# Moving the FFN weight quantisation (absolute sums, scale, rounding, bf16 ternary weights) from after the self-attention loop into that loop, and reordering the FFN prologue

A Trainium2 kernel in raw Bass, reviewed for correctness before it was run.

## The reference

~~~python
import numpy as np
import jax
import jax.numpy as jnp
def _softmax(x, axis=-1):
    return jax.nn.softmax(x, axis=axis)
def _gelu(x):
    return jax.nn.gelu(x, approximate=True)
def _silu(x):
    return jax.nn.silu(x)
def _sigmoid(x):
    return jax.nn.sigmoid(x)
def _layernorm(x, axis=-1, eps=1e-05):
    m = jnp.mean(x, axis=axis, keepdims=True)
    v = jnp.var(x, axis=axis, keepdims=True)
    return (x - m) / jnp.sqrt(v + eps)
def _scatter_add(tgt, idx, src, axis=0):
    return tgt.at[idx].add(src)
def _segment_sum(src, seg, n):
    return jax.ops.segment_sum(src, seg, n)
kernel_name = 'mk_perceiver_d1_seqx_r4_3a2d67'
def setup_inputs(seed: int=0):
    np.random.seed(seed)
    _w = jnp.asarray
    def _rec_inputs():
        import jax
        import jax.numpy as jnp
        _rk = jax.random.key(seed)
        x = -0.0002928 + 1 * jax.random.normal(jax.random.fold_in(_rk, 1), (64, 64, 256), jnp.float32)
        _lenS = 64 - jax.random.randint(jax.random.fold_in(_rk, 7), (64,), 0, max(1, 64 // 4) + 1, jnp.int32)
        _lenS2 = 256 - jax.random.randint(jax.random.fold_in(_rk, 8), (64,), 0, max(1, 256 // 4) + 1, jnp.int32)
        _ctx_1024P = jax.random.normal(jax.random.fold_in(_rk, 11), (64, 16, 256), jnp.float32)
        _ctx_1024c = jax.random.dirichlet(jax.random.fold_in(_rk, 511), 0.3 * jnp.ones((16,), jnp.float32), (64, 256))
        _ctx_1024t = jnp.einsum('bsk,bkd->bsd', _ctx_1024c, _ctx_1024P)
        _ctx_1024t = _ctx_1024t * jax.lax.rsqrt(jnp.mean(jnp.square(_ctx_1024t)) + 1e-12) * 0.953939
        ctx_1024 = -1.39393e-06 + 0.999914 * (_ctx_1024t + 0.3 * jax.random.normal(jax.random.fold_in(_rk, 611), (64, 256, 256), jnp.float32))
        return (x, ctx_1024)
    x, ctx_1024 = _rec_inputs()
    def _L0_xattn_setup():
        import jax, jax.numpy as jnp
        import numpy as np
        D_MODEL = 256
        N_HEADS = 16
        D_KEYS = D_MODEL // N_HEADS
        key = jax.random.key(seed)
        ks = jax.random.split(key, 11)
        B, L, S = (2, 512, 512)
        inp = {'queries': jax.random.normal(ks[0], (B, L, D_MODEL), dtype=jnp.float32), 'keys': jax.random.normal(ks[1], (B, S, D_MODEL), dtype=jnp.float32), 'values': jax.random.normal(ks[2], (B, S, D_MODEL), dtype=jnp.float32), 'Wq': jax.random.normal(ks[3], (D_MODEL, D_MODEL), dtype=jnp.float32) / np.sqrt(D_MODEL), 'bq': jax.random.normal(ks[4], (D_MODEL,), dtype=jnp.float32) / np.sqrt(D_MODEL), 'Wk': jax.random.normal(ks[5], (D_MODEL, D_MODEL), dtype=jnp.float32) / np.sqrt(D_MODEL), 'bk': jax.random.normal(ks[6], (D_MODEL,), dtype=jnp.float32) / np.sqrt(D_MODEL), 'Wv': jax.random.normal(ks[7], (D_MODEL, D_MODEL), dtype=jnp.float32) / np.sqrt(D_MODEL), 'bv': jax.random.normal(ks[8], (D_MODEL,), dtype=jnp.float32) / np.sqrt(D_MODEL), 'Wo': jax.random.normal(ks[9], (D_MODEL, D_MODEL), dtype=jnp.float32) / np.sqrt(D_MODEL), 'bo': jax.random.normal(ks[10], (D_MODEL,), dtype=jnp.float32) / np.sqrt(D_MODEL)}
        return inp
    _L0_xattn_all = _L0_xattn_setup()
    _L0_xattn_in = {k: v for k, v in _L0_xattn_all.items() if k in ('Wq', 'bq', 'Wk', 'bk', 'Wv', 'bv', 'Wo', 'bo')}
    del _L0_xattn_all
    def _L0_attn_setup():
        import jax, jax.numpy as jnp
        import numpy as np
        D_MODEL = 256
        N_HEADS = 16
        D_HEAD = D_MODEL // N_HEADS
        key = jax.random.key(seed)
        ks = jax.random.split(key, 5)
        s = 0.02
        return {'x': jax.random.normal(ks[0], (4, 512, D_MODEL), dtype=jnp.float32), 'w_qkv': jax.random.normal(ks[1], (D_MODEL, 3 * D_MODEL), dtype=jnp.float32) * s, 'b_qkv': jnp.zeros((3 * D_MODEL,), dtype=jnp.float32), 'w_out': jax.random.normal(ks[2], (D_MODEL, D_MODEL), dtype=jnp.float32) * s, 'b_out': jnp.zeros((D_MODEL,), dtype=jnp.float32)}
    _L0_attn_all = _L0_attn_setup()
    _L0_attn_in = {k: v for k, v in _L0_attn_all.items() if k in ('w_qkv', 'b_qkv', 'w_out', 'b_out')}
    del _L0_attn_all
    def _L0_ffn_setup():
        import jax, jax.numpy as jnp
        import numpy as np
        HIDDEN = 256
        INNER = 1024
        def _weight_quant(w):
            scale = 1.0 / jnp.clip(jnp.mean(jnp.abs(w)), 1e-05)
            wq = jnp.clip(jnp.round(w * scale), -1.0, 1.0) / scale
            return w + jax.lax.stop_gradient(wq - w)
        def _act_quant(x):
            scale = 127.0 / jnp.clip(jnp.max(jnp.abs(x), axis=-1, keepdims=True), 1e-05)
            xq = jnp.clip(jnp.round(x * scale), -128.0, 127.0) / scale
            return x + jax.lax.stop_gradient(xq - x)
        def _bitlinear(x, w):
            return jnp.einsum('bsi,oi->bso', _act_quant(x), _weight_quant(w))
        key = jax.random.key(seed)
        k0, k1, k2, k3 = jax.random.split(key, 4)
        x = jax.random.normal(k0, (4, 512, HIDDEN), dtype=jnp.float32)
        w_gate = jax.random.normal(k1, (INNER, HIDDEN), dtype=jnp.float32) / np.sqrt(HIDDEN)
        w_up = jax.random.normal(k2, (INNER, HIDDEN), dtype=jnp.float32) / np.sqrt(HIDDEN)
        w_down = jax.random.normal(k3, (HIDDEN, INNER), dtype=jnp.float32) / np.sqrt(INNER)
        return {'x': x, 'w_gate': w_gate, 'w_up': w_up, 'w_down': w_down}
    _L0_ffn_all = _L0_ffn_setup()
    _L0_ffn_in = {k: v for k, v in _L0_ffn_all.items() if k in ('w_gate', 'w_up', 'w_down')}
    del _L0_ffn_all
    return {'x': x, 'ctx_1024': ctx_1024, 'L0_xattn_Wq': _L0_xattn_in['Wq'], 'L0_xattn_bq': _L0_xattn_in['bq'], 'L0_xattn_Wk': _L0_xattn_in['Wk'], 'L0_xattn_bk': _L0_xattn_in['bk'], 'L0_xattn_Wv': _L0_xattn_in['Wv'], 'L0_xattn_bv': _L0_xattn_in['bv'], 'L0_xattn_Wo': _L0_xattn_in['Wo'], 'L0_xattn_bo': _L0_xattn_in['bo'], 'L0_attn_w_qkv': _L0_attn_in['w_qkv'], 'L0_attn_b_qkv': _L0_attn_in['b_qkv'], 'L0_attn_w_out': _L0_attn_in['w_out'], 'L0_attn_b_out': _L0_attn_in['b_out'], 'L0_ffn_w_gate': _L0_ffn_in['w_gate'], 'L0_ffn_w_up': _L0_ffn_in['w_up'], 'L0_ffn_w_down': _L0_ffn_in['w_down']}
def reference(x, ctx_1024, L0_xattn_Wq, L0_xattn_bq, L0_xattn_Wk, L0_xattn_bk, L0_xattn_Wv, L0_xattn_bv, L0_xattn_Wo, L0_xattn_bo, L0_attn_w_qkv, L0_attn_b_qkv, L0_attn_w_out, L0_attn_b_out, L0_ffn_w_gate, L0_ffn_w_up, L0_ffn_w_down):
    import jax
    import jax.numpy as jnp
    def _L0_xattn_ref(queries, keys, values, Wq, bq, Wk, bk, Wv, bv, Wo, bo):
        import jax, jax.numpy as jnp
        import numpy as np
        D_MODEL = 256
        N_HEADS = 16
        D_KEYS = D_MODEL // N_HEADS
        B, L, _ = queries.shape
        S = keys.shape[1]
        H, E = (N_HEADS, D_KEYS)
        scale = E ** (-0.5)
        q = (queries @ Wq.T + bq).reshape(B, L, H, E)
        k = (keys @ Wk.T + bk).reshape(B, S, H, E)
        v = (values @ Wv.T + bv).reshape(B, S, H, E)
        scores = jnp.einsum('blhe,bshe->bhls', q, k)
        attn = jax.nn.softmax(scores * scale, axis=-1)
        out = jnp.einsum('bhls,bshe->blhe', attn, v).reshape(B, L, H * E)
        return out @ Wo.T + bo
    def _L0_attn_ref(x, w_qkv, b_qkv, w_out, b_out):
        import jax, jax.numpy as jnp
        import numpy as np
        D_MODEL = 256
        N_HEADS = 16
        D_HEAD = D_MODEL // N_HEADS
        B, T, C = x.shape
        qkv = x @ w_qkv + b_qkv
        q, k, v = jnp.split(qkv, 3, axis=-1)
        def heads(t):
            return t.reshape(B, T, N_HEADS, D_HEAD).transpose(0, 2, 1, 3)
        q, k, v = (heads(q), heads(k), heads(v))
        att = jnp.einsum('bhqd,bhkd->bhqk', q, k) / jnp.sqrt(jnp.float32(D_HEAD))
        causal = jnp.tril(jnp.ones((T, T), dtype=bool))
        att = jnp.where(causal, att, -jnp.inf)
        att = jax.nn.softmax(att, axis=-1)
        y = jnp.einsum('bhqk,bhkd->bhqd', att, v)
        y = y.transpose(0, 2, 1, 3).reshape(B, T, C)
        return y @ w_out + b_out
    def _L0_ffn_ref(x, w_gate, w_up, w_down):
        import jax, jax.numpy as jnp
        import numpy as np
        HIDDEN = 256
        INNER = 1024
        def _weight_quant(w):
            scale = 1.0 / jnp.clip(jnp.mean(jnp.abs(w)), 1e-05)
            wq = jnp.clip(jnp.round(w * scale), -1.0, 1.0) / scale
            return w + jax.lax.stop_gradient(wq - w)
        def _act_quant(x):
            scale = 127.0 / jnp.clip(jnp.max(jnp.abs(x), axis=-1, keepdims=True), 1e-05)
            xq = jnp.clip(jnp.round(x * scale), -128.0, 127.0) / scale
            return x + jax.lax.stop_gradient(xq - x)
        def _bitlinear(x, w):
            return jnp.einsum('bsi,oi->bso', _act_quant(x), _weight_quant(w))
        gate = jax.nn.silu(_bitlinear(x, w_gate))
        up = _bitlinear(x, w_up)
        return _bitlinear(gate * up, w_down)
    x = x + _L0_xattn_ref(_layernorm(x, axis=-1), ctx_1024, ctx_1024, L0_xattn_Wq, L0_xattn_bq, L0_xattn_Wk, L0_xattn_bk, L0_xattn_Wv, L0_xattn_bv, L0_xattn_Wo, L0_xattn_bo)
    x = x + _L0_attn_ref(_layernorm(x, axis=-1), L0_attn_w_qkv, L0_attn_b_qkv, L0_attn_w_out, L0_attn_b_out)
    x = x + _L0_ffn_ref(_layernorm(x, axis=-1), L0_ffn_w_gate, L0_ffn_w_up, L0_ffn_w_down)
    return x
_drawn_inputs = setup_inputs
def setup_inputs(seed=0):
    import zlib
    import numpy as np
    out = dict(_drawn_inputs(seed))
    spreads = {'L0_attn_b_qkv': (0.0, 0.287), 'L0_attn_b_out': (0.0, 0.1)}
    factors = {'L0_xattn_bq': 4.361, 'L0_xattn_bk': 8.0}
    for name, (base, spread) in spreads.items():
        noise = np.random.default_rng([zlib.crc32(name.encode()), seed]).standard_normal(out[name].shape)
        drawn = base * np.exp(spread * noise) if base else spread * noise
        out[name] = jnp.asarray(drawn.astype(out[name].dtype))
    for name, factor in factors.items():
        out[name] = (out[name] * factor).astype(out[name].dtype)
    return out
~~~

## The kernel before

This version passed the check below.

Parts that the change does not touch are left out, as marked.

~~~python
import concourse.bass as bass
from concourse import mybir
from contextlib import ExitStack
F32 = mybir.dt.float32
BF16 = mybir.dt.bfloat16
F32R = mybir.dt.float32r
ALU = mybir.AluOpType
ACT = mybir.ActivationFunctionType
AX = mybir.AxisListType
P = 128
L = 64
S = 256
D = 256
H = 16
E = D // H
KT = D // P
PAIRS = H // 2
INNER = 1024
IT = INNER // P
EPS = 1e-5
ROUND = 12582912.0
def block_kernel(nc, x, ctx_t, wq, bq, wk, bk, wv, bv, wo, bo, w_qkv, b_qk, b_v2, w_out, b_out,
                 w_gate, w_up, w_down, ident, q_mask, q_mask8, o_mask, i_mask, h_mask, causal, out):
    B = x.shape[0]
    NT = B * L // P
# ... lines 26 to 29 left out
    with ctx:
        def sb(name, shape, dt=F32):
            return ctx.enter_context(nc.sbuf_tensor(name, shape, dt))
        def sem(name):
            return ctx.enter_context(nc.semaphore(name))
        psum = ctx.enter_context(nc.psum_tensor("psum", [P, 8, 512], F32))
# ... lines 36 to 295 left out
        def dve_v(v, t, s):
            v.wait_ge(v_mm, t * 2 + s + 1)
            nc.vector.tensor_tensor(v_sb[s][:], v_ps, bv_sb[:].unsqueeze(1).to_broadcast([P, 2, D]),
                                    ALU.add).then_inc(v_ev, 1)
        def dve_k(v, t, s):
            b = t * 2 + s
# ... lines 302 to 319 left out
        def dve_inverse(v, t, s):
            b = t * 2 + s
            v.wait_ge(exp_done, b * 8 + 8)
            v.wait_ge(rm_done, b)
            nc.vector.reciprocal(rinv[:], rsum[:]).then_inc(inv_done, 1)
        def dve_o(v, t, s):
            b = t * 2 + s
            v.wait_ge(pv_mm, b + 1)
            v.wait_ge(r_ev, b + 1)
            v.wait_ge(o_ev, b)
            nc.vector.tensor_tensor(o_prod[:], o_ps, r_sb[:], ALU.mult).then_inc(op_done, 1)
            v.wait_ge(op_done, b + 1)
            nc.vector.tensor_tensor(oT[:, :, s * L:(s + 1) * L], o_prod[:, :, 0, :],
                                    o_prod[:, :, 1, :], ALU.add).then_inc(o_ev, 1)
        def dve_y(v, t):
            v.wait_ge(y_mm, t + 1)
            v.wait_ge(xb_done, t + 1)
            r = x_all[:, bass.ds(t, 1), :].rearrange("p a d -> p (a d)")
            nc.vector.tensor_tensor(r, y_ps, r, ALU.add).then_inc(y_ev, 1)
        def dve_max(v, t, s):
            b = t * 2 + s
            for g in range(4):
                v.wait_ge(s_mm, b * 4 + g + 1)
                nc.vector.tensor_reduce(nmax[:, 2 * g:2 * g + 2],
                                        sp[g].rearrange("p (u s) -> p u s", u=2), AX.X, ALU.max,
                                        negate=True).then_inc(max_done, 1)
        def act_xt(a, t):
            a.wait_ge(xt_mm, t + 1)
            nc.scalar.activation(xnT[:], xt_ps, ACT.Copy).then_inc(xt_ev, 1)
        def act_q(a, t):
            a.wait_ge(q_mm, t + 1)
            a.wait_ge(qbd_done, t * 4)
            a.wait_ge(ql_ev, t * 2)
            for m in range(KT):
                nc.scalar.activation(qh[:, m, :], q_ps[:, m, :], ACT.Identity,
                                     bias=bq_sb[:, m:m + 1]).then_inc(q_ev, 1)
        def act_c(a, t, s):
            a.wait_ge(c_in[s], (t + 1) * 16)
            if not isinstance(t, int) or t > 0:
                a.wait_ge(v_mm, t * 2 + s - 1)
                a.wait_ge(k_mm, t * 2 + s - 1)
            nc.scalar.activation(ch[s][:], c_sb[s][:], ACT.Copy).then_inc(ch_done, 1)
        def act_k(a, t, s):
            a.wait_ge(k_mm, t * 2 + s + 1)
            for m in range(KT):
                nc.scalar.activation(kh_sb[:, m, :], k_ps[:, m, :], ACT.Identity,
                                     bias=bk_sb[:, m:m + 1]).then_inc(k_ev, 1)
        def act_pt(a, t, s):
            b = t * 2 + s
            for g in (1, 3):
                a.wait_ge(t_mm, b * 4 + g + 1)
                nc.scalar.activation(probsT[:, 2 * g:2 * g + 2, :, :].rearrange("p a b c -> p (a b c)"),
                                     sp[g], ACT.Copy).then_inc(pt_act, 1)
        def act_r(a, t, s):
            b = t * 2 + s
            a.wait_ge(r_mm, b + 1)
            a.wait_ge(op_done, b)
            nc.scalar.activation(r_sb[:].rearrange("p m h q -> p m (h q)"), r_ps,
                                 ACT.Copy).then_inc(r_ev, 1)
        def act_exp(a, t, s, before=None):
            b = t * 2 + s
            a.wait_ge(inv_done, b)
            for g in range(4):
# ... lines 383 to 385 left out
                for u in range(2):
                    j = 2 * g + u
                    nc.scalar.activation(probs[:, j, :], sp[g][:, u * S:(u + 1) * S], ACT.Exp,
                                         bias=nmax[:, j:j + 1],
                                         accum_out=rsum[:, j:j + 1]).then_inc(exp_done, 1)
        def pool_rstd(p, t):
            p.wait_ge(stats_s[0], t * 3 + 3)
            p.wait_ge(xn_s[0], t)
            nc.gpsimd.tensor_tensor(rstd[:], vare[:], minus_half[:], ALU.pow).then_inc(rstd_s[0], 1)
        def pool_xb(p, t):
            p.wait_ge(x_in, (t + 1) * 16)
            nc.gpsimd.tensor_tensor(x_all[:, bass.ds(t, 1), :].rearrange("p a d -> p (a d)"),
                                    x_sb[:], bo_sb[:], ALU.add).then_inc(xb_done, 1)
        def pool_qbd(p, t, s):
            if not isinstance(t, int) or t > 0:
                p.wait_ge(s_mm, t * 8 + 4 * s - 4)
            for q, qb, ready in ((qh, qbh, q_ev), (ql, qbl, ql_ev)):
                p.wait_ge(ready, t * 2 + 2)
                nc.gpsimd.tensor_tensor(
                    qb[s][:], q[:, :, s * L:(s + 1) * L].bitcast(F32).unsqueeze(2)
                    .to_broadcast([P, KT, 4, L]),
                    qm_sb[:].unsqueeze(1).unsqueeze(3).to_broadcast([P, KT, 4, L]),
                    ALU.mult).then_inc(qbd_done, 1)
        def pool_c(p, t, s):
            p.wait_ge(ch_done, t * 2 + s + 1)
            nc.gpsimd.tensor_tensor(cl[s][:], c_sb[s][:], ch[s][:].bitcast(F32),
                                    ALU.subtract).then_inc(cl_done, 1)
        def pool_rm(p, t, s):
# ... lines 414 to 416 left out
            nc.gpsimd.tensor_tensor(rm[:].rearrange("p m (c e) -> p (m c) e", c=4),
                                    rinv[:].unsqueeze(2).to_broadcast([P, PAIRS, 2 * E]),
                                    hm_sb[:].unsqueeze(1).to_broadcast([P, PAIRS, 2 * E]),
                                    ALU.mult).then_inc(rm_done, 1)
        with nc.Block() as block:
            @block.sync
            def _(sp_):
# ... lines 424 to 430 left out
                for dst, src in SET3:
                    sp_.dma_start(dst, src).then_inc(w3_in, 16)
                with sp_.Fori(0, NT - 1) as t:
                    sp_.wait_ge(xn_done, t + 1)
# ... lines 435 to 443 left out
            def _(pe):
                pe.wait_ge(w1_in, 16 * len(SET1))
                pe.wait_ge(w_split, 4)
                pe_xt(pe, 0)
# ... lines 448 to 450 left out
                pe_scores(pe, 0, 0)
                def body(t, first, last):
                    pe_v(pe, t, 1)
                    pe_k(pe, t, 1)
# ... lines 455 to 477 left out
            def _(v):
                nc.vector.memset(minus_half[:], -0.5).then_inc(const_set, 1)
                nc.vector.memset(ones[:], 1.0).then_inc(const_set, 1)
                dve_stats(v, 0, x_sb[:], (x_in, 16))
                dve_xn(v, 0, x_sb[:], xt_mm)
                v.wait_ge(w1_in, 16 * len(SET1))
                for n, (w, h, l) in enumerate(((wk_sb, wkh, wkl), (wv_sb, wvh, wvl))):
                    nc.vector.tensor_copy(h[:], w[:]).then_inc(w_split, 1)
# ... lines 486 to 491 left out
                dve_max(v, 0, 0)
                def body(t, first, last):
                    if not first:
                        dve_o(v, t - 1, 1)
# ... lines 496 to 522 left out
            def _(a):
                act_c(a, 0, 0)
                act_c(a, 0, 1)
                a.wait_ge(w1_in, 16 * len(SET1))
                act_xt(a, 0)
                act_q(a, 0)
# ... lines 529 to 551 left out
            def _(p):
# ... lines 553 to 555 left out
                pool_c(p, 0, 1)
                p.wait_ge(w1_in, 16 * len(SET1))
                pool_xb(p, 0)
                pool_qbd(p, 0, 0)
# ... lines 560 to 564 left out
                    if not last:
                        pool_xb(p, t + 1)
                        pool_c(p, t + 1, 0)
                    pool_rm(p, t, 1)
                    if not last:
                        pool_qbd(p, t + 1, 0)
                        pool_qbd(p, t + 1, 1)
                        pool_c(p, t + 1, 1)
                body(0, False)
                with p.Fori(1, NT - 1) as t:
                    body(t, False)
                body(NT - 1, True)
        b_set = sem("b_set")
        stats2 = sem("stats2")
        wabs_done = sem("wabs_done")
        wsum_mm = sem("wsum_mm")
        ws_ps = bank[0][:, 0:3]
        rstd2_done = sem("rstd2_done")
        xn2_done = sem("xn2_done")
        xt2_mm = sem("xt2_mm")
        xt2_ev = sem("xt2_ev")
        qk_mm = sem("qk_mm")
        qk_ev = sem("qk_ev")
        v2_mm = sem("v2_mm")
        v2_ev = sem("v2_ev")
        v2b_done = sem("v2b_done")
        qbd8_pool = sem("qbd8_pool")
        s2_mm = sem("s2_mm")
        max2_done = sem("max2_done")
        sub_done = sem("sub_done")
        exp2_done = sem("exp2_done")
        sum2_done = sem("sum2_done")
# ... lines 597 to 602 left out
        o2_ev = sem("o2_ev")
        y2_mm = sem("y2_mm")
        xb2_done = sem("xb2_done")
        y2_ev = sem("y2_ev")
        stats_s, xn_s, rstd_s = [stats2], [xn2_done], [rstd2_done]
        xv_ps = bank[0]
        xq_ps = xv_ps[:, 0:D].rearrange("p (k t) -> p k t", k=KT)
        v2_ps = xv_ps[:, D:2 * D]
        qk_ps = bank[1].rearrange("p (m t) -> p m t", m=2 * KT)
        pt_ps = [bank[2], bank[3]]
        sc_ps = [bank[4], bank[5]]
        s_both = psum[:, 4:6, :].rearrange("p a b -> p (a b)")
        o2_ps = [bank[6], bank[7]]
        y2_ps = bank[6][:, D:2 * D]
        at = lambda t: x_all[:, bass.ds(t, 1), :].rearrange("p a d -> p (a d)")
        def pe_xt2(pe, t):
            pe.wait_ge(xn2_done, t + 1)
            pe.wait_ge(v2b_done, t)
            for k in range(KT):
                last = nc.tensor.transpose(xq_ps[:, k, :], xn[:, k * P:(k + 1) * P], id_sb[:])
            last.then_inc(xt2_mm, 1)
        def pe_qkv2(pe, t):
            pe.wait_ge(xt2_ev, t + 1)
            pe.wait_ge(qk_ev, t * 4)
            for m in range(2 * KT):
                for k in range(KT):
                    last = nc.tensor.matmul(qk_ps[:, m, :], wqkv_sb[:, k, m * P:(m + 1) * P],
                                            xnT[:, k, :], start=k == 0, stop=k == KT - 1)
            last.then_inc(qk_mm, 1)
            for k in range(KT):
                last = nc.tensor.matmul(v2_ps, xnT[:, k, :], wqkv_sb[:, k, 2 * D:3 * D],
# ... lines 634 to 660 left out
        def pe_pv2(pe, t):
            pe.wait_ge(v2_ev, t * 2 + 2)
            pe.wait_ge(o2_ev, t * 2)
            pe.wait_ge(y2_ev, t)
            for m in range(KT):
# ... lines 666 to 673 left out
        def pe_out2(pe, t):
            pe.wait_ge(o2_ev, t * 2 + 2)
            for k in range(KT):
                last = nc.tensor.matmul(y2_ps, oT2[:, k, :], wout_sb[:, k, :],
# ... lines 678 to 680 left out
        def dve_max2(v, t):
            v.wait_ge(s2_mm, t + 1)
            nc.vector.tensor_reduce(nmax2[:], both, AX.X, ALU.max).then_inc(max2_done, 1)
        def dve_sub2(v, t):
            v.wait_ge(max2_done, t + 1)
# ... lines 686 to 688 left out
        def dve_sum2(v, t):
            v.wait_ge(exp2_done, t + 1)
            nc.vector.tensor_reduce(rsum2[:], sc[:], AX.X, ALU.add).then_inc(sum2_done, 1)
            v.wait_ge(sum2_done, t + 1)
            nc.vector.reciprocal(rinv2[:], rsum2[:]).then_inc(inv2_done, 1)
        def dve_o2(v, t):
            v.wait_ge(pv2_mm, t + 1)
            for i in range(2):
                ps = o2_ps[i][:, 0:KT * P].rearrange("p (m h q) -> p m h q", m=KT, h=2)
                v.wait_ge(o2_ev, t * 2 + i)
                nc.vector.tensor_scalar(o_half2[:], ps[:, :, 0, :], om_sb[:, 0:1], None,
                                        ALU.mult).then_inc(oh2_done, 1)
                v.wait_ge(oh2_done, t * 2 + i + 1)
                nc.vector.scalar_tensor_tensor(oT2[:, :, i * L:(i + 1) * L], ps[:, :, 1, :],
                                               om_sb[:, 1:2], o_half2[:], ALU.mult,
                                               ALU.add).then_inc(o2_ev, 1)
        def dve_y2(v, t):
            v.wait_ge(y2_mm, t + 1)
            v.wait_ge(xb2_done, t + 1)
            nc.vector.tensor_tensor(at(t), y2_ps, at(t), ALU.add).then_inc(y2_ev, 1)
        def dve_v2(v, t, par):
            v.wait_ge(v2_mm, t + 1)
            if not isinstance(t, int) or t > 1:
                v.wait_ge(v2_ev, t * 2 - 2)
            nc.vector.tensor_tensor(v2b[par][:], v2_ps, bv2_sb[:], ALU.add).then_inc(v2b_done, 1)
        def act_xt2(a, t):
            a.wait_ge(xt2_mm, t + 1)
            nc.scalar.activation(xnT[:], xq_ps, ACT.Copy).then_inc(xt2_ev, 1)
        def act_qk(a, t, par):
            a.wait_ge(qk_mm, t + 1)
            if not isinstance(t, int) or t > 1:
                a.wait_ge(s2_mm, t - 1)
            for m in range(2 * KT):
                nc.scalar.activation(qkT[par][:, m, :], qk_ps[:, m, :], ACT.Identity,
                                     bias=bqk_sb[:, m:m + 1]).then_inc(qk_ev, 1)
        def act_v2(a, t, par):
            a.wait_ge(v2b_done, t + 1)
            a.wait_ge(pv2_mm, t)
            for i in range(2):
                nc.scalar.activation(v2[:, i, :], v2b[par][:], ACT.Copy,
                                     scale=im_sb[:, i:i + 1]).then_inc(v2_ev, 1)
        def act_exp2(a, t):
            a.wait_ge(sub_done, t + 1)
            nc.scalar.activation(sc[:].rearrange("p a b -> p (a b)"),
                                 sc[:].rearrange("p a b -> p (a b)"), ACT.Exp).then_inc(exp2_done, 1)
        def act_pt2(a, t):
            for m in range(KT):
                a.wait_ge(t2_mm, t * 2 + m + 1)
                nc.scalar.activation(p2T[:, 4 * m:4 * m + 4, :].rearrange("p a b -> p (a b)"),
                                     pt_ps[m], ACT.Copy).then_inc(pt2_ev, 1)
        def pool_qbd8(p, t, par):
            for m in range(KT):
                p.wait_ge(qk_ev, t * 4 + m + 1)
                nc.gpsimd.tensor_tensor(
                    qbd8[par][:, m], qkT[par][:, m, :].unsqueeze(1).to_broadcast([P, 8, P]),
                    qm8_sb[:].unsqueeze(2).to_broadcast([P, 8, P]), ALU.mult).then_inc(qbd8_pool, 1)
        def pool_norm2(p, t):
            p.wait_ge(inv2_done, t + 1)
            nc.gpsimd.tensor_tensor(sc[:], sc[:], rinv2[:].unsqueeze(2).to_broadcast([P, 16, L]),
                                    ALU.mult).then_inc(norm2_done, 1)
        def pool_xb2(p, t):
            p.wait_ge(xn2_done, t + 1)
            nc.gpsimd.tensor_tensor(at(t), at(t), bout_sb[:], ALU.add).then_inc(xb2_done, 1)
        with nc.Block() as block:
            @block.tensor
            def _(pe):
                pe.wait_ge(w2_in, 16 * len(SET2))
                pe_xt2(pe, 0)
                pe_qkv2(pe, 0)
                pe_xt2(pe, 1)
                pe_qkv2(pe, 1)
                pe_xt2(pe, 2)
                pe.wait_ge(b_set, 2)
                pe_scores2(pe, 0, 0)
                def body(t, par, first=False, ahead3=True, ahead2=True, ahead1=True):
                    if ahead2:
                        pe_qkv2(pe, t + 2)
                    if ahead1:
                        pe_scores2(pe, t + 1, 1 - par)
                    if not first:
                        pe_out2(pe, t - 1)
                    pe_transpose2(pe, t)
                    if ahead3:
                        pe_xt2(pe, t + 3)
                    pe_pv2(pe, t)
                body(0, 0, first=True)
                body(1, 1)
                with pe.Fori(1, NT // 2 - 2) as n:
                    body(n * 2, 0)
                    body(n * 2 + 1, 1)
                body(NT - 4, 0)
                body(NT - 3, 1, ahead3=False)
                body(NT - 2, 0, ahead3=False, ahead2=False)
                body(NT - 1, 1, ahead3=False, ahead2=False, ahead1=False)
                pe_out2(pe, NT - 1)
                pe.wait_ge(wabs_done, 3)
                pe.wait_ge(xt2_ev, NT)
                nc.tensor.matmul(ws_ps, ones[:], w_abs[:], start=True, stop=True).then_inc(wsum_mm, 1)
            @block.vector
            def _(v):
                v.wait_ge(w2_in, 16 * len(SET2))
                nc.vector.tensor_copy(id_b[:], id_sb[:]).then_inc(b_set, 1)
                nc.vector.tensor_copy(ca_b[:], ca_sb[:].unsqueeze(1).to_broadcast([P, 8, L]))\
                  .then_inc(b_set, 1)
                for t in range(2):
                    dve_stats(v, t, at(t))
                    dve_xn(v, t, at(t), xt2_mm)
                    dve_v2(v, t, t)
                dve_stats(v, 2, at(2))
                dve_xn(v, 2, at(2), xt2_mm)
                dve_max2(v, 0)
                dve_sub2(v, 0)
                def body(t, par, first=False, ahead3=True, ahead2=True, ahead1=True):
                    if ahead3:
                        dve_stats(v, t + 3, at(t + 3))
                    dve_sum2(v, t)
                    if ahead3:
                        dve_xn(v, t + 3, at(t + 3), xt2_mm)
                    if ahead2:
                        dve_v2(v, t + 2, par)
                    if ahead1:
                        dve_max2(v, t + 1)
                    if not first:
                        dve_y2(v, t - 1)
                    if ahead1:
                        dve_sub2(v, t + 1)
                    dve_o2(v, t)
                body(0, 0, first=True)
                body(1, 1)
                with v.Fori(1, NT // 2 - 2) as n:
                    body(n * 2, 0)
                    body(n * 2 + 1, 1)
                body(NT - 4, 0)
                body(NT - 3, 1, ahead3=False)
                body(NT - 2, 0, ahead3=False, ahead2=False)
                body(NT - 1, 1, ahead3=False, ahead2=False, ahead1=False)
                dve_y2(v, NT - 1)
            @block.scalar
            def _(a):
                a.wait_ge(w2_in, 16 * len(SET2))
                for t in range(2):
                    act_xt2(a, t)
                    act_qk(a, t, t)
                act_xt2(a, 2)
                act_v2(a, 0, 0)
                act_exp2(a, 0)
                def body(t, par, ahead3=True, ahead2=True, ahead1=True):
                    if ahead2:
                        act_qk(a, t + 2, par)
                    act_pt2(a, t)
                    if ahead3:
                        act_xt2(a, t + 3)
                    if ahead1:
                        act_exp2(a, t + 1)
                        act_v2(a, t + 1, 1 - par)
                body(0, 0)
                body(1, 1)
                with a.Fori(1, NT // 2 - 2) as n:
                    body(n * 2, 0)
                    body(n * 2 + 1, 1)
                body(NT - 4, 0)
                body(NT - 3, 1, ahead3=False)
                body(NT - 2, 0, ahead3=False, ahead2=False)
                body(NT - 1, 1, ahead3=False, ahead2=False, ahead1=False)
                a.wait_ge(w3_in, 16 * len(SET3))
                for i in range(3):
                    if i > 0:
                        a.wait_ge(wabs_done, i)
                    nc.scalar.activation(probs[:].rearrange("p a b -> p (a b)"), w_raw[i][:], ACT.Abs,
                                         accum_out=w_abs[:, i:i + 1]).then_inc(wabs_done, 1)
            @block.gpsimd
            def _(p):
                p.wait_ge(w2_in, 16 * len(SET2))
                pool_rstd(p, 0)
                pool_xb2(p, 0)
                pool_rstd(p, 1)
                pool_qbd8(p, 0, 0)
                pool_xb2(p, 1)
                pool_rstd(p, 2)
                pool_qbd8(p, 1, 1)
                pool_xb2(p, 2)
                def body(t, par, ahead3=True, ahead2=True):
                    if ahead3:
                        pool_rstd(p, t + 3)
                    pool_norm2(p, t)
                    if ahead2:
                        pool_qbd8(p, t + 2, par)
                    if ahead3:
                        pool_xb2(p, t + 3)
                body(0, 0)
                body(1, 1)
                with p.Fori(1, NT // 2 - 2) as n:
                    body(n * 2, 0)
                    body(n * 2 + 1, 1)
                body(NT - 4, 0)
                body(NT - 3, 1, ahead3=False)
                body(NT - 2, 0, ahead3=False, ahead2=False)
                body(NT - 1, 1, ahead3=False, ahead2=False)
        wscale = sem("wscale")
        wq_act = sem("wq_act")
        wq_step = sem("wq_step")
        stats3 = sem("stats3")
        rstd3_done = sem("rstd3_done")
        xn3_done = sem("xn3_done")
        aq = sem("aq")
        fgu_done = sem("fgu_done")
        xs_done = sem("xs_done")
        xq_done = sem("xq_done")
        xqt_mm = sem("xqt_mm")
        xqt_ev = sem("xqt_ev")
        gate_mm = sem("gate_mm")
        up_mm = sem("up_mm")
        silu_done = sem("silu_done")
        hid_done = sem("hid_done")
        up_ev = sem("up_ev")
        hqs = sem("hqs")
        fd_done = sem("fd_done")
        hs_done = sem("hs_done")
        hq_done = sem("hq_done")
        ht_mm = sem("ht_mm")
        ht_ev = sem("ht_ev")
        down_mm = sem("down_mm")
        fin_done = sem("fin_done")
        out_done = [sem(f"out_done{s}") for s in range(2)]
        stats_s, xn_s, rstd_s = [stats3], [xn3_done], [rstd3_done]
        xqt_ps = bank[0][:, 0:D].rearrange("p (k t) -> p k t", k=KT)
        g_ps, u_ps, h_ps = bank[1:3], bank[3:5], bank[5:7]
        d_ps = bank[7][:, 0:D]
        wb = [wg_b[:].rearrange("p k n -> p (k n)"), wu_b[:].rearrange("p k n -> p (k n)"),
              wd_b[:].rearrange("p k n -> p (k n)")]
        def dve_scale_x(v, t):
            v.wait_ge(xn3_done, t + 1)
            nc.vector.tensor_reduce(amax[:], xn[:], AX.X, ALU.max,
                                    apply_absolute_value=True).then_inc(aq, 1)
            v.wait_ge(aq, t * 3 + 1)
            nc.vector.tensor_scalar(amaxc[:], amax[:], EPS, 1.0 / 127.0, ALU.max,
                                    ALU.mult).then_inc(aq, 1)
            v.wait_ge(aq, t * 3 + 2)
            v.wait_ge(xs_done, t)
            nc.vector.reciprocal(ascale[:], amaxc[:]).then_inc(aq, 1)
        def dve_fgu(v, t, par):
            v.wait_ge(aq, t * 3 + 2)
            if not isinstance(t, int) or t > 1:
                v.wait_ge(up_ev, t * 2 - 2)
            nc.vector.tensor_scalar(fgu[par][:], w_mean[:, 0:2], amaxc[:, 0:1], None,
                                    ALU.mult).then_inc(fgu_done, 1)
        def dve_clip_x(v, t):
            v.wait_ge(xs_done, t + 1)
            nc.vector.tensor_scalar(xq[:], xq[:], ROUND + 127.0, ROUND - 128.0, ALU.min,
                                    ALU.max).then_inc(xq_done, 1)
        def dve_hmax(v, t, par):
            v.wait_ge(hid_done, t * 2 + 2)
            nc.vector.tensor_reduce(hmax[:], hid[par], AX.X, ALU.max,
                                    apply_absolute_value=True).then_inc(hqs, 1)
        def dve_scale_h(v, t):
            v.wait_ge(hqs, t * 3 + 1)
            nc.vector.tensor_scalar(hmaxc[:], hmax[:], EPS, 1.0 / 127.0, ALU.max,
                                    ALU.mult).then_inc(hqs, 1)
            v.wait_ge(hqs, t * 3 + 2)
            v.wait_ge(hs_done, t)
            nc.vector.reciprocal(hscale[:], hmaxc[:]).then_inc(hqs, 1)
        def dve_fd(v, t, par):
            v.wait_ge(hqs, t * 3 + 2)
            if not isinstance(t, int) or t > 1:
                v.wait_ge(fin_done, t - 1)
            nc.vector.tensor_scalar(fd[par][:], hmaxc[:], w_mean[:, 2:3], None,
                                    ALU.mult).then_inc(fd_done, 1)
        def dve_clip_h(v, t):
            v.wait_ge(hs_done, t + 1)
            nc.vector.tensor_scalar(hq[:], hq[:], ROUND + 127.0, ROUND - 128.0, ALU.min,
                                    ALU.max).then_inc(hq_done, 1)
        def dve_fin(v, t, par):
            v.wait_ge(down_mm, t + 1)
            v.wait_ge(fd_done, t + 1)
            v.wait_ge(out_done[par], t * 8 - 8 * par)
            nc.vector.scalar_tensor_tensor(y_sb[par][:], d_ps, fd[par][:, 0:1], at(t), ALU.mult,
                                           ALU.add).then_inc(fin_done, 1)
        def act_scale_x(a, t):
            a.wait_ge(aq, t * 3 + 3)
            a.wait_ge(xqt_mm, t)
            nc.scalar.activation(xq[:], xn[:], ACT.Copy, bias=ROUND,
                                 scale=ascale[:, 0:1]).then_inc(xs_done, 1)
        def act_xqt(a, t):
            a.wait_ge(xqt_mm, t + 1)
            a.wait_ge(up_mm, t * 2)
            nc.scalar.activation(xqT[:], xqt_ps, ACT.Copy, bias=-ROUND).then_inc(xqt_ev, 1)
        def act_silu_up(a, t, par):
            a.wait_ge(fgu_done, t + 1)
            if not isinstance(t, int) or t > 1:
                a.wait_ge(hs_done, t - 1)
            for n in range(2):
# ... lines 980 to 982 left out
                nc.scalar.activation(silu[:, half], g_ps[n], ACT.Silu,
                                     scale=fgu[par][:, 0:1]).then_inc(silu_done, 1)
                a.wait_ge(up_mm, t * 2 + n + 1)
                nc.scalar.activation(hid[par][:, half], u_ps[n], ACT.Copy,
                                     scale=fgu[par][:, 1:2]).then_inc(up_ev, 1)
        def pool_hid(p, t, par):
            for n in range(2):
                half = slice(n * 512, (n + 1) * 512)
                p.wait_ge(up_ev, t * 2 + n + 1)
                nc.gpsimd.tensor_tensor(hid[par][:, half], hid[par][:, half], silu[:, half],
                                        ALU.mult).then_inc(hid_done, 1)
        def act_scale_h(a, t, par):
            a.wait_ge(hqs, t * 3 + 3)
            a.wait_ge(ht_mm, t * 2)
            nc.scalar.activation(hq[:], hid[par], ACT.Copy, bias=ROUND,
                                 scale=hscale[:, 0:1]).then_inc(hs_done, 1)
        def act_ht(a, t):
            for n in range(2):
                a.wait_ge(ht_mm, t * 2 + n + 1)
                a.wait_ge(down_mm, t)
                nc.scalar.activation(hqT[:, 4 * n:4 * n + 4, :].rearrange("p a b -> p (a b)"),
                                     h_ps[n], ACT.Copy, bias=-ROUND).then_inc(ht_ev, 1)
        def pe_xq(pe, t):
            pe.wait_ge(xq_done, t + 1)
            pe.wait_ge(xqt_ev, t)
# ... lines 1008 to 1037 left out
                                        start=k == 0, stop=k == IT - 1)
            last.then_inc(down_mm, 1)
        with nc.Block() as block:
            @block.sync
            def _(sp_):
                with sp_.Fori(0, NT // 2) as n:
                    for par in range(2):
                        sp_.wait_ge(fin_done, n * 2 + par + 1)
                        sp_.dma_start(out_v[bass.ds(n * 2 + par, 1)].rearrange("a p d -> (a p) d"),
                                      y_sb[par][:]).then_inc(out_done[par], 16)
                for par in range(2):
                    sp_.wait_ge(out_done[par], 16 * (NT // 2))
            @block.tensor
            def _(pe):
                pe_xq(pe, 0)
                pe_xq(pe, 1)
                pe.wait_ge(wq_step, 9)
                pe_gate_up(pe, 0)
                def body(t, ahead2=True, ahead1=True):
                    if ahead1:
                        pe_gate_up(pe, t + 1)
                    if ahead2:
                        pe_xq(pe, t + 2)
                    if not isinstance(t, int) or t > 0:
                        pe_ht(pe, t - 1)
                    if not isinstance(t, int) or t > 1:
                        pe_down(pe, t - 2)
                body(0)
                body(1)
                with pe.Fori(2, NT - 2) as t:
                    body(t)
                body(NT - 2, ahead2=False)
                body(NT - 1, ahead2=False, ahead1=False)
                pe_ht(pe, NT - 1)
                pe_down(pe, NT - 2)
                pe_down(pe, NT - 1)
            @block.vector
            def _(v):
                v.wait_ge(y2_ev, NT)
                v.wait_ge(wsum_mm, 1)
                nc.vector.tensor_scalar(w_mean[:], ws_ps, 1.0 / (D * INNER), EPS, ALU.mult,
                                        ALU.max).then_inc(wscale, 1)
                v.wait_ge(wscale, 1)
                nc.vector.reciprocal(w_scale[:], w_mean[:]).then_inc(wscale, 1)
                for t in range(3):
                    dve_stats(v, t, at(t))
                    dve_xn(v, t, at(t), xs_done)
                    dve_scale_x(v, t)
                    if t < 2:
                        dve_fgu(v, t, t)
                    dve_clip_x(v, t)
                for i in range(3):
                    v.wait_ge(wq_act, i + 1)
                    nc.vector.tensor_scalar(w_raw[i][:], w_raw[i][:], ROUND + 1.0, ROUND - 1.0,
                                            ALU.min, ALU.max).then_inc(wq_step, 1)
                    v.wait_ge(wq_step, 3 * i + 1)
                    for n in range(2):
                        half = slice(n * INNER, (n + 1) * INNER)
                        nc.vector.tensor_scalar(wb[i][:, half], w_raw[i][:, half], -ROUND, None,
                                                ALU.add).then_inc(wq_step, 1)
                def body(t, par, ahead3=True, ahead2=True):
                    dve_hmax(v, t, par)
                    if ahead3:
                        dve_stats(v, t + 3, at(t + 3))
                    dve_scale_h(v, t)
                    if ahead2:
                        dve_fgu(v, t + 2, par)
                    if ahead3:
                        dve_xn(v, t + 3, at(t + 3), xs_done)
                        dve_scale_x(v, t + 3)
                    if not isinstance(t, int) or t > 1:
                        dve_fin(v, t - 2, par)
                    dve_fd(v, t, par)
                    dve_clip_h(v, t)
                    if ahead3:
                        dve_clip_x(v, t + 3)
                body(0, 0)
                body(1, 1)
                with v.Fori(1, NT // 2 - 2) as n:
                    body(n * 2, 0)
                    body(n * 2 + 1, 1)
                body(NT - 4, 0)
                body(NT - 3, 1, ahead3=False)
                body(NT - 2, 0, ahead3=False, ahead2=False)
                body(NT - 1, 1, ahead3=False, ahead2=False)
                dve_fin(v, NT - 2, 0)
                dve_fin(v, NT - 1, 1)
            @block.scalar
            def _(a):
                for t in range(3):
                    act_scale_x(a, t)
                    if t == 0:
                        act_xqt(a, 0)
                a.wait_ge(wscale, 2)
                for i in range(3):
                    nc.scalar.activation(w_raw[i][:], w_raw[i][:], ACT.Copy, bias=ROUND,
                                         scale=w_scale[:, i:i + 1]).then_inc(wq_act, 1)
                act_xqt(a, 1)
                act_silu_up(a, 0, 0)
                def body(t, par, ahead3=True, ahead2=True, ahead1=True):
                    if ahead1:
                        act_silu_up(a, t + 1, 1 - par)
                    if ahead2:
                        act_xqt(a, t + 2)
                    act_scale_h(a, t, par)
                    if ahead3:
                        act_scale_x(a, t + 3)
                    if not isinstance(t, int) or t > 0:
                        act_ht(a, t - 1)
                body(0, 0)
                body(1, 1)
                with a.Fori(1, NT // 2 - 2) as n:
                    body(n * 2, 0)
                    body(n * 2 + 1, 1)
# ... lines 1152 to 1157 left out
            def _(p):
                for t in range(3):
                    pool_rstd(p, t)
                pool_hid(p, 0, 0)
                def body(t, par, ahead3=True, ahead1=True):
                    if ahead3:
                        pool_rstd(p, t + 3)
# ... lines 1165 to 1174 left out
_NAMES = ["x", "ctx_t", "wq", "bq", "wk", "bk", "wv", "bv", "wo", "bo", "w_qkv", "b_qk", "b_v2", "w_out",
          "b_out", "w_gate", "w_up", "w_down", "ident", "q_mask", "q_mask8", "o_mask", "i_mask",
          "h_mask", "causal"]
def kernel(**inputs):
# ... lines 1179 to 1202 left out
    for name, v in zip(_NAMES, laid):
        v = np.ascontiguousarray(v)
        arrays[f"in_{name}"] = v
        args.append(nc.dram_tensor(f"in_{name}", v.shape, mybir.dt.from_np(v.dtype),
                                   kind="ExternalInput").ap())
    out = nc.dram_tensor("out", a["x"].shape, F32, kind="ExternalOutput").ap()
# ... lines 1209 to 1212 left out
~~~

## The change

The ternary quantisation of the three FFN weight matrices used to stand between the attention phase and the first FFN matmul. The change spreads it over the attention loop. ScalarE takes the absolute sums in trips 0 and 1, TensorE and VectorE form the scales in trip NT-4, and ScalarE rounding and VectorE clipping follow one matrix per trip. The column-sum matmul gets free columns of bank 7, so it no longer has to wait for bank 0. The FFN prologue is then reordered so that the first gate/up matmul and its activation start as soon as tile 0 is quantised.

~~~diff
--- before.py
+++ after.py
@@ -576,10 +576,13 @@
                 body(NT - 1, True)
         b_set = sem("b_set")
         stats2 = sem("stats2")
         wabs_done = sem("wabs_done")
+        wscale = sem("wscale")
+        wq_act = sem("wq_act")
+        wq_step = sem("wq_step")
         wsum_mm = sem("wsum_mm")
-        ws_ps = bank[0][:, 0:3]
+        ws_ps = bank[7][:, D:D + 3]
         rstd2_done = sem("rstd2_done")
         xn2_done = sem("xn2_done")
         xt2_mm = sem("xt2_mm")
         xt2_ev = sem("xt2_ev")
@@ -614,8 +617,40 @@
         s_both = psum[:, 4:6, :].rearrange("p a b -> p (a b)")
         o2_ps = [bank[6], bank[7]]
         y2_ps = bank[6][:, D:2 * D]
         at = lambda t: x_all[:, bass.ds(t, 1), :].rearrange("p a d -> p (a d)")
+        wb = [wg_b[:].rearrange("p k n -> p (k n)"), wu_b[:].rearrange("p k n -> p (k n)"),
+              wd_b[:].rearrange("p k n -> p (k n)")]
+        def act_wabs(a, i):
+            if i == 0:
+                a.wait_ge(w3_in, 16 * len(SET3))
+            else:
+                a.wait_ge(wabs_done, i)
+            nc.scalar.activation(probs[:].rearrange("p a b -> p (a b)"), w_raw[i][:], ACT.Abs,
+                                 accum_out=w_abs[:, i:i + 1]).then_inc(wabs_done, 1)
+        def pe_wsum(pe, t):
+            pe.wait_ge(wabs_done, 3)
+            pe.wait_ge(o2_ev, t * 2)
+            nc.tensor.matmul(ws_ps, ones[:], w_abs[:], start=True, stop=True).then_inc(wsum_mm, 1)
+        def dve_wscale(v):
+            v.wait_ge(wsum_mm, 1)
+            nc.vector.tensor_scalar(w_mean[:], ws_ps, 1.0 / (D * INNER), EPS, ALU.mult,
+                                    ALU.max).then_inc(wscale, 1)
+            v.wait_ge(wscale, 1)
+            nc.vector.reciprocal(w_scale[:], w_mean[:]).then_inc(wscale, 1)
+        def act_wround(a, i):
+            a.wait_ge(wscale, 2)
+            nc.scalar.activation(w_raw[i][:], w_raw[i][:], ACT.Copy, bias=ROUND,
+                                 scale=w_scale[:, i:i + 1]).then_inc(wq_act, 1)
+        def dve_wternary(v, i):
+            v.wait_ge(wq_act, i + 1)
+            nc.vector.tensor_scalar(w_raw[i][:], w_raw[i][:], ROUND + 1.0, ROUND - 1.0,
+                                    ALU.min, ALU.max).then_inc(wq_step, 1)
+            v.wait_ge(wq_step, 3 * i + 1)
+            for n in range(2):
+                half = slice(n * INNER, (n + 1) * INNER)
+                nc.vector.tensor_scalar(wb[i][:, half], w_raw[i][:, half], -ROUND, None,
+                                        ALU.add).then_inc(wq_step, 1)
         def pe_xt2(pe, t):
             pe.wait_ge(xn2_done, t + 1)
             pe.wait_ge(v2b_done, t)
             for k in range(KT):
@@ -759,15 +794,19 @@
                 pe_qkv2(pe, 1)
                 pe_xt2(pe, 2)
                 pe.wait_ge(b_set, 2)
                 pe_scores2(pe, 0, 0)
-                def body(t, par, first=False, ahead3=True, ahead2=True, ahead1=True):
+                def body(t, par, first=False, ahead3=True, ahead2=True, ahead1=True, wsum=False):
                     if ahead2:
                         pe_qkv2(pe, t + 2)
+                    if wsum:
+                        pe_wsum(pe, t)
                     if ahead1:
                         pe_scores2(pe, t + 1, 1 - par)
                     if not first:
                         pe_out2(pe, t - 1)
+                    if wsum:
+                        pe.wait_ge(wscale, 1)
                     pe_transpose2(pe, t)
                     if ahead3:
                         pe_xt2(pe, t + 3)
                     pe_pv2(pe, t)
@@ -775,16 +814,13 @@
                 body(1, 1)
                 with pe.Fori(1, NT // 2 - 2) as n:
                     body(n * 2, 0)
                     body(n * 2 + 1, 1)
-                body(NT - 4, 0)
+                body(NT - 4, 0, wsum=True)
                 body(NT - 3, 1, ahead3=False)
                 body(NT - 2, 0, ahead3=False, ahead2=False)
                 body(NT - 1, 1, ahead3=False, ahead2=False, ahead1=False)
                 pe_out2(pe, NT - 1)
-                pe.wait_ge(wabs_done, 3)
-                pe.wait_ge(xt2_ev, NT)
-                nc.tensor.matmul(ws_ps, ones[:], w_abs[:], start=True, stop=True).then_inc(wsum_mm, 1)
             @block.vector
             def _(v):
                 v.wait_ge(w2_in, 16 * len(SET2))
                 nc.vector.tensor_copy(id_b[:], id_sb[:]).then_inc(b_set, 1)
@@ -797,16 +833,21 @@
                 dve_stats(v, 2, at(2))
                 dve_xn(v, 2, at(2), xt2_mm)
                 dve_max2(v, 0)
                 dve_sub2(v, 0)
-                def body(t, par, first=False, ahead3=True, ahead2=True, ahead1=True):
+                def body(t, par, first=False, ahead3=True, ahead2=True, ahead1=True,
+                         scale=False, ternary=None):
                     if ahead3:
                         dve_stats(v, t + 3, at(t + 3))
                     dve_sum2(v, t)
                     if ahead3:
                         dve_xn(v, t + 3, at(t + 3), xt2_mm)
                     if ahead2:
                         dve_v2(v, t + 2, par)
+                    if scale:
+                        dve_wscale(v)
+                    if ternary is not None:
+                        dve_wternary(v, ternary)
                     if ahead1:
                         dve_max2(v, t + 1)
                     if not first:
                         dve_y2(v, t - 1)
@@ -817,12 +858,12 @@
                 body(1, 1)
                 with v.Fori(1, NT // 2 - 2) as n:
                     body(n * 2, 0)
                     body(n * 2 + 1, 1)
-                body(NT - 4, 0)
-                body(NT - 3, 1, ahead3=False)
-                body(NT - 2, 0, ahead3=False, ahead2=False)
-                body(NT - 1, 1, ahead3=False, ahead2=False, ahead1=False)
+                body(NT - 4, 0, scale=True)
+                body(NT - 3, 1, ahead3=False, ternary=0)
+                body(NT - 2, 0, ahead3=False, ahead2=False, ternary=1)
+                body(NT - 1, 1, ahead3=False, ahead2=False, ahead1=False, ternary=2)
                 dve_y2(v, NT - 1)
             @block.scalar
             def _(a):
                 a.wait_ge(w2_in, 16 * len(SET2))
@@ -831,32 +872,30 @@
                     act_qk(a, t, t)
                 act_xt2(a, 2)
                 act_v2(a, 0, 0)
                 act_exp2(a, 0)
-                def body(t, par, ahead3=True, ahead2=True, ahead1=True):
+                def body(t, par, ahead3=True, ahead2=True, ahead1=True, sums=(), rounded=None):
                     if ahead2:
                         act_qk(a, t + 2, par)
+                    for i in sums:
+                        act_wabs(a, i)
+                    if rounded is not None:
+                        act_wround(a, rounded)
                     act_pt2(a, t)
                     if ahead3:
                         act_xt2(a, t + 3)
                     if ahead1:
                         act_exp2(a, t + 1)
                         act_v2(a, t + 1, 1 - par)
-                body(0, 0)
-                body(1, 1)
+                body(0, 0, sums=(0, 1))
+                body(1, 1, sums=(2,))
                 with a.Fori(1, NT // 2 - 2) as n:
                     body(n * 2, 0)
                     body(n * 2 + 1, 1)
-                body(NT - 4, 0)
-                body(NT - 3, 1, ahead3=False)
-                body(NT - 2, 0, ahead3=False, ahead2=False)
+                body(NT - 4, 0, rounded=0)
+                body(NT - 3, 1, ahead3=False, rounded=1)
+                body(NT - 2, 0, ahead3=False, ahead2=False, rounded=2)
                 body(NT - 1, 1, ahead3=False, ahead2=False, ahead1=False)
-                a.wait_ge(w3_in, 16 * len(SET3))
-                for i in range(3):
-                    if i > 0:
-                        a.wait_ge(wabs_done, i)
-                    nc.scalar.activation(probs[:].rearrange("p a b -> p (a b)"), w_raw[i][:], ACT.Abs,
-                                         accum_out=w_abs[:, i:i + 1]).then_inc(wabs_done, 1)
             @block.gpsimd
             def _(p):
                 p.wait_ge(w2_in, 16 * len(SET2))
                 pool_rstd(p, 0)
@@ -883,11 +922,8 @@
                 body(NT - 4, 0)
                 body(NT - 3, 1, ahead3=False)
                 body(NT - 2, 0, ahead3=False, ahead2=False)
                 body(NT - 1, 1, ahead3=False, ahead2=False)
-        wscale = sem("wscale")
-        wq_act = sem("wq_act")
-        wq_step = sem("wq_step")
         stats3 = sem("stats3")
         rstd3_done = sem("rstd3_done")
         xn3_done = sem("xn3_done")
         aq = sem("aq")
@@ -913,10 +949,8 @@
         stats_s, xn_s, rstd_s = [stats3], [xn3_done], [rstd3_done]
         xqt_ps = bank[0][:, 0:D].rearrange("p (k t) -> p k t", k=KT)
         g_ps, u_ps, h_ps = bank[1:3], bank[3:5], bank[5:7]
         d_ps = bank[7][:, 0:D]
-        wb = [wg_b[:].rearrange("p k n -> p (k n)"), wu_b[:].rearrange("p k n -> p (k n)"),
-              wd_b[:].rearrange("p k n -> p (k n)")]
         def dve_scale_x(v, t):
             v.wait_ge(xn3_done, t + 1)
             nc.vector.tensor_reduce(amax[:], xn[:], AX.X, ALU.max,
                                     apply_absolute_value=True).then_inc(aq, 1)
@@ -1049,11 +1083,11 @@
                     sp_.wait_ge(out_done[par], 16 * (NT // 2))
             @block.tensor
             def _(pe):
                 pe_xq(pe, 0)
-                pe_xq(pe, 1)
                 pe.wait_ge(wq_step, 9)
                 pe_gate_up(pe, 0)
+                pe_xq(pe, 1)
                 def body(t, ahead2=True, ahead1=True):
                     if ahead1:
                         pe_gate_up(pe, t + 1)
                     if ahead2:
@@ -1073,29 +1107,15 @@
                 pe_down(pe, NT - 1)
             @block.vector
             def _(v):
                 v.wait_ge(y2_ev, NT)
-                v.wait_ge(wsum_mm, 1)
-                nc.vector.tensor_scalar(w_mean[:], ws_ps, 1.0 / (D * INNER), EPS, ALU.mult,
-                                        ALU.max).then_inc(wscale, 1)
-                v.wait_ge(wscale, 1)
-                nc.vector.reciprocal(w_scale[:], w_mean[:]).then_inc(wscale, 1)
                 for t in range(3):
                     dve_stats(v, t, at(t))
                     dve_xn(v, t, at(t), xs_done)
                     dve_scale_x(v, t)
                     if t < 2:
                         dve_fgu(v, t, t)
                     dve_clip_x(v, t)
-                for i in range(3):
-                    v.wait_ge(wq_act, i + 1)
-                    nc.vector.tensor_scalar(w_raw[i][:], w_raw[i][:], ROUND + 1.0, ROUND - 1.0,
-                                            ALU.min, ALU.max).then_inc(wq_step, 1)
-                    v.wait_ge(wq_step, 3 * i + 1)
-                    for n in range(2):
-                        half = slice(n * INNER, (n + 1) * INNER)
-                        nc.vector.tensor_scalar(wb[i][:, half], w_raw[i][:, half], -ROUND, None,
-                                                ALU.add).then_inc(wq_step, 1)
                 def body(t, par, ahead3=True, ahead2=True):
                     dve_hmax(v, t, par)
                     if ahead3:
                         dve_stats(v, t + 3, at(t + 3))
@@ -1123,18 +1143,14 @@
                 dve_fin(v, NT - 2, 0)
                 dve_fin(v, NT - 1, 1)
             @block.scalar
             def _(a):
-                for t in range(3):
-                    act_scale_x(a, t)
-                    if t == 0:
-                        act_xqt(a, 0)
-                a.wait_ge(wscale, 2)
-                for i in range(3):
-                    nc.scalar.activation(w_raw[i][:], w_raw[i][:], ACT.Copy, bias=ROUND,
-                                         scale=w_scale[:, i:i + 1]).then_inc(wq_act, 1)
+                act_scale_x(a, 0)
+                act_xqt(a, 0)
+                act_scale_x(a, 1)
+                act_silu_up(a, 0, 0)
                 act_xqt(a, 1)
-                act_silu_up(a, 0, 0)
+                act_scale_x(a, 2)
                 def body(t, par, ahead3=True, ahead2=True, ahead1=True):
                     if ahead1:
                         act_silu_up(a, t + 1, 1 - par)
                     if ahead2:
~~~

## The check

The check is the build for the chip, then a run in the instruction-level simulator with its race detector on. The run must end, and the outputs must be finite and agree with the reference within bounds. The ways it can end:

A. it passes
B. a data race: two accesses to the same memory (SBUF, PSUM or DRAM) that nothing orders, a PSUM bank conflict among them
C. a semaphore race: a wait that different increments can meet, or an increment or clear that is not ordered with a wait and can change what the wait sees
D. deadlock or hang: instructions wait on each other for ever, whether the build finds the cycle, the simulator stops, or the run times out
E. NaN or inf turns up in an output or on the way
F. wrong values: finite, but they differ from the reference by more than the check allows
G. a read of memory that was never written or still holds another tile's data, or an access out of bounds
H. the build refuses the kernel: no space, an operand or instruction that the hardware rules do not allow, or a check of the builder such as low-precision accumulation
I. the chip stops the program with an error

## The review, before the run

With B=64 and L=64, NT is 32. The attention loops run trips 0 and 1, then `Fori(1, NT // 2 - 2)` covers 2..27, then 28..31 unrolled. The new work sits only in unrolled trips (0, 1, 28–31), so no new wait depends on a loop register.

**Bank 7, new home of `ws_ps`.** `ws_ps = bank[7][:, D:D + 3]` shares a bank with `o2_ps[1]`, which `dve_o2` reads in columns 0–255.
- Before the write, `pe_wsum` waits `o2_ev >= 56`. That is both halves of tiles 0..27, so VectorE has finished with the bank.
- `start=True` clears written-bits over the bank (the Trainium skill, "PSUM — Partial Sum Buffer"). No group is open there, since tile 27's results are consumed and `pe_pv2(28)` is issued later.
- After the write, VectorE reads under `wsum_mm >= 1`. TensorE waits `wscale >= 1` before `pe_transpose2(28)`, hence before `pe_pv2(28)` touches bank 7. The scores and `pe_out2` issued in between use other banks.
- `wscale` 1 is attached to the only instruction that reads `ws_ps`; the reciprocal reads SBUF.

**Deadlock in trip 28.**
- TensorE runs `pe_qkv2(30)`, `pe_wsum`, `pe_scores2(29)`, `pe_out2(27)`, then waits for `wscale`.
- VectorE reaches `dve_wscale` after `dve_v2(30)`, which needs only `pe_qkv2(30)`. It precedes `dve_max2(29)`, which needs the later scores.
- `o2_ev` 56 comes from VectorE trip 27, which needs `pe_pv2(27)`, already issued.
- ScalarE blocks in `act_wround(0)` on `wscale >= 2`, after `act_qk(30)`. What VectorE needs first (`exp2_done` 29, `xt2_ev` 31) comes from ScalarE trip 27. No cycle.

**Later trips.** `dve_wternary(0/1/2)` in VectorE trips 29/30/31 waits `wq_act` 1/2/3, raised in ScalarE trips 28/29/30. Each is one trip earlier, and no ScalarE trip needs a later VectorE ternary.

**Counts.** `wabs_done` reaches 3, `wscale` 2, `wq_act` 3 and `wq_step` 9. Each has one incrementing engine. `wq_step >= 3*i+1` needs all earlier increments plus this clip. TensorE keeps `wq_step >= 9` before the gate matmul.

**`w_raw`, `w_abs`, `w_mean`.** The absolute sum of matrix 0 waits for `w3_in`; the others wait for their predecessor, which also orders the scratch writes to `probs`. Rounding in place follows all three reads through `wabs_done`, `wsum_mm` and `wscale`. `dve_fgu` and `dve_fd` read `w_mean` after VectorE itself waited for `wscale`.

**Bank 0.** The dropped `xt2_ev >= NT` only protected the old place of `ws_ps`. The FFN's `pe_xq(0)` waits `xq_done`, which follows FFN work on ScalarE and VectorE issued after their last bank 0 reads.

**FFN prologue.**
- TensorE runs `pe_xq(0)`, gate/up 0, `pe_xq(1)`. ScalarE runs scale 0, xqt 0, scale 1, silu/up 0, xqt 1, scale 2.
- `act_xqt(1)` needs `xqt_mm` 2 and `up_mm` 2. `pe_xq(1)` needs `xq_done` 2, fed by `act_scale_x(1)`, which stands before the silu.
- `act_silu_up(0)` needs `fgu_done` 1, raised before `dve_clip_x(0)`.
- VectorE may wait in `dve_clip_x(2)` for `act_scale_x(2)`, but nothing ahead of that scale needs later VectorE work.
- `xq` is rewritten only under `xqt_mm >= t`, `xqT` under `up_mm >= 2*t`.

**Numerics and build.** The arithmetic and operands are the same, with no new SBUF tensor or semaphore. Abs and Copy were already used on these operands.

**Least trusted.** `probs` is now scratch in attention trips 0 and 1, and `wg_b/wu_b/wd_b` are written in trips 29–31. The allocations are not shown, and `hid[par]` used without `[:]` hints that some buffers are views. An alias with a live attention buffer would be a race. In the visible code `probs` serves only cross-attention and this scratch, while `wb` serves only the FFN. A `hid` view of `probs` would be harmless, because its writes follow the sums.

A 86%, B 6%, C 1%, D 3%, E 0.5%, F 2%, G 0.5%, H 0.5%, I 0.5%.

Forecast: A

## The result

The version passed the check.

## Which parts matter

Each of these was run through the same check:

- the change without its part at lines 770 to 786 (from `pe_transpose2(pe, t)`) of the kernel before: deadlocked ("DeadlockException: Deadlock detected! / simulate(): machine quiescent with 18 timeline(s) still parked — deadlock: /   core 0 I-2087: parked on SemWait { wait: SyncWait { sync_type: semaphore, id: 171, ant_name: Some("y2_ev"), wait_mode: sem_ge_imm, wait_value: Some(28), wait_reg: None }, receive_overhead_ns: 12 }")
- the change without its part at lines 1077 to 1136 (from `v.wait_ge(wsum_mm, 1)`) of the kernel before: failed with a data race ("RaceCondition: Single-core race (core 0) / READ(w_mean) without proper synchronization with prior op WRITE(w_mean) which is DVE instruction #1460, but this READ is only synchronized with DVE instructions through #1459. / Prior Instruction I-3269 : DVE TensorScalarPtr wait:S[wsum_mm]>=1 out=[dt.float32@w_mean_set:[[3, 128], [1, 3]]] in=[dt.float32@psum_set+3840:[[4096, 128], [1, 3]], 0.000003814697265625, 0.00001] op0=AluOpType.mult reverse0=False op1=AluOpType.max reverse1=False apply_transpose=False is_tensor_scalar_addr=False is_scalar_tensor_tensor=Fa")

## Why

The version passes with the race detector on. Two runs with a part left out show what two of its parts carry.

**Where the column sum is issued.** Without the part from `pe_transpose2(pe, t)`, TensorE's last trips lose `wsum=True` and the `wscale` wait. The sum matmul goes back to its old place, after `pe_out2(pe, NT - 1)`.

VectorE still runs `body(NT - 4, 0, scale=True)`, which is trip 28 with NT = 32. On VectorE, `dve_wscale(v)` stands before `dve_y2(v, t - 1)`. On TensorE, `pe_pv2(pe, 28)` stands before the trailing matmul.

`dve_y2(v, 27)` raises `y2_ev` to 28, and `pe_pv2(pe, 28)` waits for exactly that with `pe.wait_ge(y2_ev, t)`. So TensorE waits for an instruction behind `dve_wscale`, and `dve_wscale` waits on `wsum_mm` for a matmul behind TensorE's wait. The tool's parked wait on `y2_ev` with value 28 fits this cycle.

In the passing version `pe_wsum(pe, 28)` stands before `pe_pv2(pe, 28)`, and the cycle is gone.

**Each semaphore step happens once.** Without the part from `v.wait_ge(wsum_mm, 1)`, the FFN phase repeats the scale and rounding work already done in the attention loop. By then `wscale` is at least 2, so the second `v.wait_ge(wscale, 1)` is already met. It no longer orders the reciprocal after the second write of `w_mean`.

The tool reports a read of `w_mean` ordered only through instruction #1459, while the write is #1460. It prints the write but not the reader; the repeated reciprocal fits. The Trainium skill, "VectorE: DVE Perf Modes", says program order on VectorE does not make such a read safe.

The printed input `psum_set+3840` is 7 × 512 + 256, the new place of `ws_ps` in bank 7.

**Bank 7.** `pe.wait_ge(o2_ev, t * 2)` asks for 56 in trip 28, so `dve_o2` has finished tile 27 before the matmul writes. Nothing earlier in TensorE's trip 28 waits for that `dve_o2`, which is last in VectorE's trip. Dropping the wait would leave a matmul write and a VectorE read of one bank unordered (not run).

Afterwards, `pe_pv2(pe, 28)` cannot reach bank 7 before VectorE has read the sum. The `wscale` wait says so directly. The `y2_ev` wait says it again, since `dve_y2(v, 27)` follows `dve_wscale` on VectorE. Removing only the `wscale` wait would therefore probably still pass (not run).

**Weights in place.** Rounding overwrites `w_raw` only after `a.wait_ge(wscale, 2)`. That follows the matmul, which waited for `wabs_done` 3, so all three absolute sums have read it. TensorE reads the bf16 weights under `pe.wait_ge(wq_step, 9)`, and one pass gives 3 × 3 = 9.

**FFN prologue.** `act_scale_x(a, 1)` stands before `act_silu_up(a, 0, 0)`. `act_xqt(a, 1)` waits `up_mm` 2, which gate/up of tile 0 supplies. No run isolates this reorder.

Each left-out part bundles several edits, so the runs do not isolate one wait. They also do not show that the change saves time.

## On a chip

The pass does not show that the moved work is hidden behind attention. The Trainium skill, "SBUF — State Buffer", says a VectorE `tensor_scalar` in a 2-port mode that starts first locks GpSimd out for the whole instruction, so `dve_wternary` may delay `pool_norm2` in the last trips; that costs time, not correctness.

## The review in hindsight

The forecast was right. The deciding step was the deadlock walk of trip 28: `dve_wscale` "precedes `dve_max2(29)`", and TensorE issues `pe_wsum` before anything that needs VectorE's later work. The first left-out run shows that this placement matters. The counts paragraph, with "Each has one incrementing engine" and totals of 2, 3 and 9, covers what the second run breaks by doing the work twice.

One detail is inexact. "`dve_v2(30)`, which needs only `pe_qkv2(30)`" skips `v.wait_ge(v2_ev, t * 2 - 2)`, here 58. It is met because `act_v2(a, 28, ...)` runs in ScalarE's trip 27.

The bank 7 paragraph is right that the `wscale` wait holds back `pe_pv2(28)`; it names no second guard. The wait `pe.wait_ge(y2_ev, t)` orders it too, and it is the very wait on which the first left-out run parked.

The worry about `probs` and the weight buffers was not borne out: the race detector reported nothing for the full version.

## What to carry to other kernels

When work moves between engines' loops, place producer and consumer in each in-order stream and check that no wait standing before the producer depends on something behind the consumer. A moved block must also leave its old place. A wait with a fixed value, on a semaphore that is not reset in between, orders only the first pass, because on a repeat the earlier increments already meet it, and program order on VectorE alone does not protect a dependent read.
